# A change to a kernel

A Trainium2 kernel in raw Bass. Each change is traced through the code before it is run; then its result is given, and at the end why.

## The inputs

From the reference program:

~~~python
kernel_name = 'mk_conv_attn_hybrid_d2_conv_nhwc256_r4_9e0107'
~~~

The reference program's inputs, by name, type and shape:

~~~text
x: float32 [8, 56, 56, 64]
L0_conv_W1: float32 [32, 64, 4]
L0_conv_B1: float32 [32, 4]
L0_conv_G1: float32 [32, 4]
L0_conv_Be1: float32 [32, 4]
L0_conv_M1: float32 [32, 4]
L0_conv_V1: float32 [32, 4]
L0_conv_W2: float32 [32, 3, 3, 4, 4]
L0_conv_B2: float32 [32, 4]
L0_conv_G2: float32 [32, 4]
L0_conv_Be2: float32 [32, 4]
L0_conv_M2: float32 [32, 4]
L0_conv_V2: float32 [32, 4]
L0_conv_W3: float32 [32, 4, 64]
L0_conv_B3: float32 [32, 64]
L0_conv_G3: float32 [32, 64]
L0_conv_Be3: float32 [32, 64]
L0_conv_M3: float32 [32, 64]
L0_conv_V3: float32 [32, 64]
L1_attn_ln_gamma: float32 [64]
L1_attn_ln_beta: float32 [64]
L1_attn_f_in_proj_w: float32 [256, 64]
L1_attn_f_conv_w: float32 [128, 1, 4]
L1_attn_f_conv_b: float32 [128]
L1_attn_f_x_proj_w: float32 [48, 128]
L1_attn_f_dt_proj_w: float32 [128, 16]
L1_attn_f_dt_proj_b: float32 [128]
L1_attn_f_A_log: float32 [128, 16]
L1_attn_f_D: float32 [128]
L1_attn_f_out_proj_w: float32 [64, 128]
L1_attn_b_in_proj_w: float32 [256, 64]
L1_attn_b_conv_w: float32 [128, 1, 4]
L1_attn_b_conv_b: float32 [128]
L1_attn_b_x_proj_w: float32 [48, 128]
L1_attn_b_dt_proj_w: float32 [128, 16]
L1_attn_b_dt_proj_b: float32 [128]
L1_attn_b_A_log: float32 [128, 16]
L1_attn_b_D: float32 [128]
L1_attn_b_out_proj_w: float32 [64, 128]
L1_ffn_Wr: float32 [64, 8]
L1_ffn_br: float32 [8]
L1_ffn_ln_g: float32 [8, 64]
L1_ffn_ln_b: float32 [8, 64]
L1_ffn_W1: float32 [8, 64, 256]
L1_ffn_b1: float32 [8, 256]
L1_ffn_W2: float32 [8, 256, 64]
L1_ffn_b2: float32 [8, 64]
~~~

## The kernel

This version passes the check below. Parts that the changes do not touch are left out, as marked.

~~~python
import concourse.bass as bass
from concourse import mybir
from contextlib import ExitStack
F32 = mybir.dt.float32
BF16 = mybir.dt.bfloat16
ALU = mybir.AluOpType
ACT = mybir.ActivationFunctionType
AX = mybir.AxisListType
NB, HH, WW, C = 8, 56, 56, 64
TOK = HH * WW
ROWS = 8
CH = ROWS * WW
NCH = TOK // CH
# ... lines 14 to 19 left out
DI, DS, DR, TAPS = 128, 16, 16, 4
EX, HID = 8, 256
MT = EX * HID // 128
# ... lines 23 to 35 left out
STEPS = 2 * NCH
def build(nc, T):
    ctx = ExitStack()
    with ctx:
# ... lines 40 to 111 left out
        hs = sb("hs", [DI, 3, CH])
        cb = sb("cb", [DI, 3, CH])
        hc = sb("hc", [DI, 3, CH])
# ... lines 115 to 126 left out
        wb = hs
        xn32 = cb[0:C, :, :]
# ... lines 129 to 132 left out
        ps = [ctx.enter_context(nc.psum_tensor(f"ps{i}", [128, 512], F32)) for i in range(8)]
# ... lines 134 to 149 left out
        with nc.Block() as block:
# ... lines 151 to 178 left out
            def _(dve):
# ... lines 180 to 190 left out
                then(V.tensor_tensor(w2[:, :, :].rearrange("p t (a b) -> p t a b", b=PD),
                                     w2c[:, :, :].unsqueeze(2).to_broadcast(wide),
                                     quad_mask[:, :].unsqueeze(1).unsqueeze(3).to_broadcast(wide), ALU.mult))
                dve.wait_ge(s_pool, 5)
                then(V.tensor_tensor(bng[:, :], bng[:, :], bnv[:, :], ALU.mult))
                then(V.tensor_tensor(w3c[:, :], w3c[:, :], bng[:, 18:82], ALU.mult))
# ... lines 197 to 202 left out
                then(V.tensor_tensor(bnb[:, :], bnb[:, :], bng[:, 0:18], ALU.mult))
                then(V.tensor_tensor(bnb[:, :], bnb[:, :], bnbe[:, :], ALU.add))
                then(V.tensor_scalar(nb3[:, :], bnb[:, 2:18], -1.0, None, ALU.mult))
# ... lines 206 to 208 left out
                for d in range(2):
                    then(V.tensor_tensor(wx[d][:, :, :], wx[d][:, :, :], tapw[d][:, :, :], ALU.mult))
                dve.wait_ge(s_w3x, 16 * 6)
                wide = [96, ZT, 4, C]
                then(V.tensor_tensor(w3[:, :, :, :], w3x[:, :, :].unsqueeze(2).to_broadcast(wide),
                                     four_mask[:, :].unsqueeze(1).unsqueeze(3).to_broadcast(wide), ALU.mult))
                dve.wait_ge(s_act, 2)
                for d in range(2):
                    then(V.tensor_scalar(dvec[d][:, 3:3 + DS], dvec[d][:, 3:3 + DS], -1.0, None, ALU.mult))
# ... lines 218 to 221 left out
                for e in range(EX):
                    then(V.tensor_scalar(we1[:, 2 * e:2 * e + 2, :], we1[:, 2 * e:2 * e + 2, :],
                                         lng[:, e:e + 1], None, ALU.mult))
# ... lines 225 to 261 left out
        bb_ps, cb_ps, a_ok, cb_ok = sem("bb_ps"), sem("cb_ps"), sem("a_ok"), sem("cb_ok")
        bu_ok, h_ok, hc_ok, st_ok, y_acc = (sem(n) for n in ("bu_ok", "h_ok", "hc_ok", "st_ok", "y_acc"))
# ... lines 264 to 281 left out
        def norm_mean(link, src, i):
            V, st = nc.vector, stat[:, i]
            link(V.reduce_sum(st[:, 0, :], src, axis=AX.X))
            link(V.tensor_scalar(st[:, 0, :], st[:, 0, :], 1.0 / C, None, ALU.mult))
        def norm_var(link, src, xc, i):
            V, st = nc.vector, stat[:, i]
            link(V.tensor_tensor(xc, src, bc_last(st[:, 0, :], C), ALU.subtract))
            link(V.tensor_tensor(tmp[:, 2], xc, xc, ALU.mult))
            link(V.reduce_sum(st[:, 5, :], tmp[:, 2], axis=AX.X))
            link(V.tensor_scalar(st[:, 5, :], st[:, 5, :], 1.0 / C, None, ALU.mult))
            V.tensor_scalar(st[:, 1, :], st[:, 5, :], LN_EPS, None, ALU.add).then_inc(pw_req, 1)
        def norm_again(dve, link, i, pw_n):
            V, st = nc.vector, stat[:, i]
            dve.wait_ge(pw_done, pw_n + 1)
            link(V.tensor_tensor(st[:, 3, :], st[:, 5, :], st[:, 2, :], ALU.mult))
            link(V.tensor_tensor(st[:, 3, :], st[:, 3, :], st[:, 2, :], ALU.mult))
# ... lines 298 to 316 left out
        def keep_xT(c, bank):
            return nc.scalar.activation(xT[:, c % 2, :], bank[0:C, 0:CH], ACT.Copy)
# ... lines 319 to 365 left out
        with nc.Fori(0, NB) as img:
            with nc.Block() as block:
# ... lines 368 to 511 left out
                def _(act):
                    A = nc.scalar
# ... lines 514 to 521 left out
                    def evac_h2(c):
# ... lines 523 to 525 left out
                        A.activation(h2[:, c % 2, :], ps[2][:, 0:CH], ACT.Relu,
                                     bias=bnb[:, 1:2], scale=bng[:, 1:2])
                        A.activation(h2p[:, c % 2, 0, :], ps[2][:, 0:CH], ACT.Relu,
                                     bias=bnb[:, 1:2], scale=bng[:, 1:2]).then_inc(h2_p, 1)
                    def part(c, i):
                        act.wait_ge(h2_r, 2 * c + i)
                        A.activation(h2p[:, c % 2, i, :], sp[:, i, :], ACT.Copy).then_inc(h2_p, 1)
                    def evac_xn(c):
                        act.wait_ge(xn_ps, c + 1)
                        t0 = c * CH
                        A.activation(xn[0:C, 3 + t0:3 + t0 + CH], ps[0][0:C, 0:CH], ACT.Identity,
                                     bias=gb[:, 1:2], scale=gb[:, 0:1])
                        A.activation(xn[C:128, 2 + t0:2 + t0 + CH], ps[0][0:C, 0:CH], ACT.Identity,
                                     bias=gb[:, 1:2], scale=gb[:, 0:1]).then_inc(xn_sb, 1)
                    def rectify(c, m):
# ... lines 541 to 545 left out
                        A.activation(rz[:, (c * n + m) % 4, :], ps[4 + j % 4][:, 0:CH], ACT.Relu,
# ... lines 547 to 576 left out
                def _(dve):
# ... lines 578 to 599 left out
                    def tokens_out(c):
                        r, st = res[:, c * KT:(c + 1) * KT, :], stat[:, c % 2]
                        link(V.tensor_tensor(tmp[:, 1], tmp[:, 0], bc_last(st[:, 2, :], C), ALU.mult))
# ... lines 603 to 606 left out
                        V.tensor_tensor(xnt[:, c % 2, :, 0, :], tmp[:, 1], bc_last(st[:, 4, :], C), ALU.mult)\
# ... lines 608 to 635 left out
                        c, d, z = i // 4, (i // 2) % 2, i % 2
                        t0 = c * CH
                        if i >= 8:
                            pe.wait_ge(b_sb, i - 7)
                        bank = ps[i % 8][:, 0:CH]
                        if z:
                            nc.tensor.matmul(bank, wz[d][:, :], xn[0:C, t0 + 3:t0 + 3 + CH], start=True, stop=True)\
                                .then_inc(b_ps, 1)
                        else:
                            at = t0 + 3 * d
                            nc.tensor.matmul(bank, wx[d][:, 0, :], xn[:, at:at + CH], start=True, stop=False)
                            nc.tensor.matmul(bank, wx[d][:, 1, :], xn[:, at + 2:at + 2 + CH], start=False, stop=True)\
                                .then_inc(b_ps, 1)
                @block.scalar
                def _(act):
                    for i in range(2 * STEPS):
                        c, d, z = i // 4, (i // 2) % 2, i % 2
                        act.wait_ge(b_ps, i + 1)
                        if z:
                            nc.scalar.activation(zs[d][:, c * CH:(c + 1) * CH], ps[i % 8][:, 0:CH], ACT.Silu)\
                                .then_inc(b_sb, 1)
                        else:
                            nc.scalar.activation(u[d][:, c * CH:(c + 1) * CH], ps[i % 8][:, 0:CH], ACT.Silu,
                                                 bias=dvec[d][:, 0:1]).then_inc(b_sb, 1)
            def ucols(k):
                c = chunk_of(k)
                return u[k % 2][:, c * CH:(c + 1) * CH]
            POST_AT = 3
            with nc.Block() as block:
                @block.tensor
                def _(pe):
                    def prep_dt(k):
                        d = k % 2
                        if k >= 2:
                            pe.wait_ge(yz_ok, k - 1)
                        nc.tensor.matmul(ps[0][:, 0:CH], wdt[d][:, :], ucols(k), start=True, stop=True)\
                            .then_inc(dt_ps, 1)
                    def prep_bc(k):
                        d, c = k % 2, chunk_of(k)
                        if k:
                            pe.wait_ge(bcT_sb, k)
                        for j in range(KT):
                            last = nc.tensor.matmul(ps[1][0:TT, 32 * j:32 * j + 32],
                                                    u[d][:, c * CH + j * TT:c * CH + (j + 1) * TT], wbc[d][:, :],
                                                    start=True, stop=True)
                        last.then_inc(bc_ps, 1)
                    def prep_T(k):
                        pe.wait_ge(bc_tok, k + 1)
                        out = ps[1][0:96, 0:CH // 2].bitcast(BF16)
                        for j in range(KT):
                            last = nc.tensor.transpose(out[:, j * TT:(j + 1) * TT],
                                                       bct[:, j].rearrange("p a b -> p (a b)"), identb[0:TT, 0:TT])
                        last.then_inc(bcT_ps, 1)
                    def fold(g):
                        k, s = g // DS, g % DS
                        pe.wait_ge(hc_ok, g + 1)
                        if s == 0 and k >= 2:
                            pe.wait_ge(y_tok, k - 1)
                        bank = ps[2 if k % 2 == 0 else 7]
                        for j in range(KT):
                            last = nc.tensor.matmul(bank[0:TT, j * 128:(j + 1) * 128],
                                                    hc[:, g % 3, j * TT:(j + 1) * TT], ident[:, :], is_transpose=True,
                                                    start=(s == 0 and j == 0), stop=(s == DS - 1 and j == KT - 1),
                                                    skip_group_check=True)
                        last.then_inc(y_acc, 1)
                    def post(k):
                        pe.wait_ge(y_tok, k + 1)
                        if k + 1 < STEPS:
                            pe.wait_ge(dt_ok, k + 2)
                        for j in range(KT):
                            last = nc.tensor.transpose(ps[0][:, j * TT:(j + 1) * TT], ytok[:, j * 128:(j + 1) * 128],
                                                       ident[0:TT, 0:TT])
                        last.then_inc(yT_ps, 1)
                    prep_dt(0)
                    prep_bc(0)
                    prep_T(0)
                    G = STEPS * DS
                    for g in range(G):
                        k, s = g // DS, g % DS
                        if s == 0:
# ... lines 716 to 724 stand in the diff
                            fold(g - 3)
                        if s == POST_AT + 1 and k:
                            post(k - 1)
                        if s == 7 and k + 1 < STEPS:
                            prep_bc(k + 1)
                        if s == 8 and k + 1 < STEPS:
                            prep_dt(k + 1)
                        if s == 12 and k + 1 < STEPS:
                            prep_T(k + 1)
                    for g in range(G - 3, G):
                        fold(g)
                    post(STEPS - 1)
                @block.scalar
                def _(act):
                    A = nc.scalar
                    A.preload_act_table_set("natural_log_exp_and_others")
                    def soft_exp(k):
                        act.wait_ge(dt_x, k + 1)
                        A.activation(sp[:, 1, :], sp[:, 0, :], ACT.Exp).then_inc(dt_e, 1)
                    def soft_y(k):
                        act.wait_ge(dt_e, k + 1)
                        A.activation(sp[:, 2, :], sp[:, 1, :], ACT.Copy, bias=1.0).then_inc(dt_y, 1)
                    def soft_ln(k):
                        act.wait_ge(dt_y, k + 1)
                        A.activation(sp[:, 3, :], sp[:, 2, :], ACT.Ln).then_inc(dt_l, 1)
                    def copy_bc(k):
                        act.wait_ge(bcT_ps, k + 1)
                        A.activation(bc3[0:96, k % 2, :], ps[1][0:96, 0:CH // 2].bitcast(BF16), ACT.Copy)\
                            .then_inc(bcT_sb, 1)
                    soft_exp(0)
                    soft_y(0)
                    soft_ln(0)
                    copy_bc(0)
                    G = STEPS * DS
                    for g in range(G):
                        k, s = g // DS, g % DS
                        if s == 0:
                            act.wait_ge(dt_ok, k + 1)
                        if g >= 3:
# ... lines 764 to 773 stand in the diff
                                .then_inc(y_tok, 1)
                        if k + 1 < STEPS:
                            if s == 10:
                                soft_exp(k + 1)
                            if s == 11:
                                soft_y(k + 1)
                            if s == 12:
                                soft_ln(k + 1)
                            if s == 13:
                                copy_bc(k + 1)
                    act.wait_ge(y_acc, G)
                    A.activation(ytok[:, :], ps[2 if (STEPS - 1) % 2 == 0 else 7][0:TT, :], ACT.Copy)\
                        .then_inc(y_tok, 1)
                @block.vector
                def _(dve):
                    V = nc.vector
                    def soft_x(k):
                        dve.wait_ge(dt_ps, k + 1)
                        if k >= 2:
                            dve.wait_ge(gated, k - 1)
                        V.tensor_scalar(sp[:, 0, :], ps[0][:, 0:CH], dvec[k % 2][:, 1:2], DT_CLAMP, ALU.add, ALU.min)\
                            .then_inc(dt_x, 1)
                    def soft_rest(k):
                        dve.wait_ge(dt_y, k + 1)
                        V.scalar_tensor_tensor(sp[:, 1, :], sp[:, 2, :], -1.0, sp[:, 1, :], ALU.add, ALU.subtract)\
                            .then_inc(dt_r, 1)
                    def soft_max(k):
                        dve.wait_ge(dt_s, k + 1)
                        V.scalar_tensor_tensor(dtv[:, k % 2, :], ps[0][:, 0:CH], dvec[k % 2][:, 1:2], sp[:, 3, :],
                                               ALU.add, ALU.max).then_inc(dt_ok, 1)
                    def soft_sub(k):
                        dve.wait_ge(dt_l, k + 1)
                        dve.wait_ge(dt_r, k + 1)
                        V.tensor_tensor(sp[:, 3, :], sp[:, 3, :], sp[:, 1, :], ALU.subtract).then_inc(dt_s, 1)
                    def soft_u(k):
                        dve.wait_ge(dt_ok, k + 1)
                        V.tensor_tensor(dtu[:, k % 2, :], dtv[:, k % 2, :], ucols(k), ALU.mult).then_inc(dtu_ok, 1)
                    def split_bc(k, i):
                        if i == 0:
                            dve.wait_ge(bc_ps, k + 1)
                            if k:
                                dve.wait_ge(bcT_ps, k)
                        else:
                            dve.wait_ge(bc_part, 4 * k + i)
                        src = tile4(ps[1], 2 * DS)
                        if i == 0:
                            V.tensor_copy(bct[:, :, 0, :], src).then_inc(bc_part, 1)
                        elif i == 1:
                            V.tensor_tensor(bcr[:, :, :], src, bct[:, :, 0, :], ALU.subtract).then_inc(bc_part, 1)
                        elif i == 2:
                            V.tensor_copy(bct[:, :, 1, :], bcr[:, :, :]).then_inc(bc_part, 1)
                        elif i == 3:
                            V.tensor_tensor(bcr[:, :, :], bcr[:, :, :], bct[:, :, 1, :], ALU.subtract)\
                                .then_inc(bc_part, 1)
                        else:
                            V.tensor_copy(bct[:, :, 2, :], bcr[:, :, :]).then_inc(bc_tok, 1)
                    def y_plus_ud(k):
                        dve.wait_ge(yT_ps, k + 1)
                        V.scalar_tensor_tensor(sp[:, 0, :], ucols(k), dvec[k % 2][:, 2:3], ps[0][:, 0:CH],
                                               ALU.mult, ALU.add).then_inc(yz_ok, 1)
                    def bu(g):
                        k = g // DS
                        dve.wait_ge(bb_ps, g + 1)
                        if g % DS == 0:
                            dve.wait_ge(dtu_ok, k + 1)
                        if g >= 3:
                            dve.wait_ge(h_ok, g - 2)
                        V.tensor_tensor(dBu[:, g % 3, :], ps[3 + g % 2][:, 0:CH], dtu[:, k % 2, :], ALU.mult)\
                            .then_inc(bu_ok, 1)
                    def scan(g):
                        s, d = g % DS, (g // DS) % 2
# ... lines 845 to 855 stand in the diff
                        if s == 8:
                            soft_x(k)
                        if s == 9:
                            split_bc(k, 3)
                        if s == 11:
                            soft_rest(k)
                        if s == 12:
                            soft_sub(k)
                        if s == 13:
                            soft_max(k)
                        if s == 14:
                            soft_u(k)
                    def prepare_after(k, s):
                        if s == 7:
                            split_bc(k, 1)
                        if s == 8:
                            split_bc(k, 2)
                        if s == 9:
                            split_bc(k, 4)
                    V.memset(state[:, :, :], 0.0).then_inc(st0, 1)
                    dve.wait_ge(st0, 1)
                    soft_x(0)
                    for i in range(5):
                        split_bc(0, i)
                    soft_rest(0)
                    soft_sub(0)
                    soft_max(0)
                    soft_u(0)
                    G = STEPS * DS
                    bu(0)
                    for g in range(G):
# ... lines 887 to 892 stand in the diff
                            prepare_before(k + 1, s)
# ... lines 894 to 899 stand in the diff
                    P = nc.gpsimd
                    G = STEPS * DS
                    def gate(k):
                        c = chunk_of(k)
                        z = zs[k % 2][:, c * CH:(c + 1) * CH]
                        pool.wait_ge(yz_ok, k + 1)
                        P.tensor_tensor(z, z, sp[:, 0, :], ALU.mult).then_inc(gated, 1)
                    for g in range(G):
                        k, s, d = g // DS, g % DS, (g // DS) % 2
# ... lines 909 to 918 stand in the diff
            with nc.Block() as block:
                @block.tensor
                def _(pe):
                    def outp(c):
                        if c >= 4:
                            pe.wait_ge(o_rd, c - 3)
                        for j in range(KT):
                            t0 = c * CH + j * TT
                            for d in range(2):
                                last = nc.tensor.matmul(ps[3 + c % 4][0:TT, j * C:(j + 1) * C], zs[d][:, t0:t0 + TT],
                                                        wo[d][:, :], start=(d == 0), stop=(d == 1))
                        last.then_inc(o_ps, 1)
                    def tokens_T(c):
                        pe.wait_ge(d_tok, c + 1)
                        if c:
                            pe.wait_ge(dT_sb, c)
                            pe.wait_ge(dp_r, 2 * c - 1)
                        for j in range(KT):
                            last = nc.tensor.transpose(ps[2][:, j * TT:(j + 1) * TT],
                                                       xnt[:, c % 2, j].rearrange("p a b -> p (a b)"),
                                                       ident[0:TT, 0:TT])
                        last.then_inc(dT_ps, 1)
                    def logits(c):
                        pe.wait_ge(dT_sb, c + 1)
                        for j in range(KT):
                            last = nc.tensor.matmul(ps[7][0:TT, (c * KT + j) * EX:(c * KT + j + 1) * EX],
                                                    xn32[:, c % 2, j * TT:(j + 1) * TT], wr[:, :],
                                                    start=True, stop=True)
                        last.then_inc(lg_ps, 1)
                    for c in range(3):
                        outp(c)
                    for c in range(NCH):
                        tokens_T(c)
                        if c + 3 < NCH:
                            outp(c + 3)
                        logits(c)
                @block.scalar
                def _(act):
                    for c in range(NCH):
                        act.wait_ge(dT_ps, c + 1)
                        A = nc.scalar
                        cols = slice(c * CH, (c + 1) * CH)
                        A.activation(tok_parts[:, 0, cols], ps[2][:, 0:CH], ACT.Copy).then_inc(dp_a, 1)
                        A.activation(tok_parts[0:C, 1, cols], ps[2][0:C, 0:CH], ACT.Copy)
                        if c >= 2:
                            act.wait_ge(lg_ps, c - 1)
                        A.activation(xn32[:, c % 2, :], ps[2][0:C, 0:CH], ACT.Copy).then_inc(dT_sb, 1)
                        act.wait_ge(dp_r, 2 * c + 1)
                        A.activation(tok_parts[C:128, 0, cols], hc[C:128, 0, :], ACT.Copy).then_inc(dp_a, 1)
                        act.wait_ge(dp_r, 2 * c + 2)
                        A.activation(tok_parts[C:128, 1, cols], hc[C:128, 1, :], ACT.Copy).then_inc(dp_a, 1)
                @block.gpsimd
                def _(pool):
                    for c in range(NCH):
                        i = c % 2
                        pool.wait_ge(pw_req, 2 * NCH + 2 * c + 1)
                        nc.gpsimd.tensor_tensor(stat[:, i, 2, :], stat[:, i, 1, :], half_pow[0:TT, 0:KT], ALU.pow)\
                            .then_inc(pw_done, 1)
                        pool.wait_ge(pw_req, 2 * NCH + 2 * c + 2)
                        nc.gpsimd.tensor_tensor(stat[:, i, 4, :], stat[:, i, 3, :], half_pow[0:TT, 0:KT], ALU.pow)\
                            .then_inc(pw_done, 1)
                @block.vector
                def _(dve):
                    V = nc.vector
                    link = linker(dve, d_ch)
                    def residual(c):
                        r = res[:, c * KT:(c + 1) * KT, :]
                        dve.wait_ge(o_ps, c + 1)
                        V.tensor_tensor(r, tile4(ps[3 + c % 4], C), r, ALU.add).then_inc(o_rd, 1)
                        dve.wait_ge(o_rd, c + 1)
                        norm_mean(link, r, c % 2)
                    def normalised(c):
                        link(V.tensor_tensor(tmp[:, 1], tmp[:, 0], bc_last(stat[:, c % 2, 2, :], C), ALU.mult))
                    def tokens(c):
                        st = stat[:, c % 2]
                        dve.wait_ge(pw_done, 2 * NCH + 2 * c + 2)
                        if c >= 2:
                            dve.wait_ge(dT_ps, c - 1)
                        V.tensor_tensor(xnt[:, c % 2, :, 0, :], tmp[:, 1], bc_last(st[:, 4, :], C), ALU.mult)
                        V.tensor_tensor(xnt[:, c % 2, :, 1, :], tmp[:, 1], bc_last(st[:, 4, :], C), ALU.mult)\
                            .then_inc(d_tok, 1)
                        link(V.tensor_tensor(sq2[:, c * KT:(c + 1) * KT], st[:, 3, :], st[:, 4, :], ALU.mult))
                    def remainder_hi(c):
# ... lines 1002 to 1005 left out
                        V.tensor_tensor(hc[C:128, 0, :], ps[2][C:128, 0:CH], tok_parts[C:128, 0, cols], ALU.subtract)\
                            .then_inc(dp_r, 1)
                    def remainder_mid(c):
# ... lines 1009 to 1011 left out
                        V.tensor_tensor(hc[C:128, 1, :], hc[C:128, 0, :], tok_parts[C:128, 0, cols], ALU.subtract)\
# ... lines 1013 to 1042 left out
            with nc.Block() as block:
                G = NCH * MT
                @block.tensor
                def _(pe):
# ... lines 1047 to 1055 left out
                    def down(g):
                        P = g // 4
                        pe.wait_ge(g_ok, g + 2)
                        if g % 4 == 0 and P >= 2:
                            pe.wait_ge(ye_dve, P - 1)
                        for i in range(2):
                            m = ORDER[(g + i) % MT]
                            last = nc.tensor.matmul(ps[3 + P % 2][C * i:C * i + C, 0:CH], we2[:, m, :],
# ... lines 1064 to 1098 left out
                    for g in range(0, G, 2):
                        c, m = g // MT, g % MT
                        down(g)
                        if g + 4 < G:
# ... lines 1103 to 1105 left out
                        if g + 5 < G:
# ... lines 1107 to 1112 left out
                def _(act):
                    A = nc.scalar
                    def read_bank6(q):
                        what, of = BANK6[q][1:]
                        act.wait_ge(wb_ps, q + 1)
                        if what == "parts":
                            out = A.activation(wT[:, of % 2, :], ps[6][0:3 * EX, 0:CH // 2].bitcast(BF16), ACT.Copy)
                        elif what == "pair":
                            if of >= 3:
                                act.wait_ge(ye_dve, of - 2)
                            out = A.activation(wb[:, of % 3, :], ps[6][:, 0:CH], ACT.Copy)
# ... lines 1124 to 1128 left out
                    for g in range(G):
# ... lines 1130 to 1133 left out
                        A.activation(hg[:, g % 4, :], ps[UP[g % 4]][:, 0:CH], ACT.Gelu, bias=be1[:, m:m + 1])\
                            .then_inc(g_ok, 1)
                        if g == 3:
                            act.wait_ge(e_req, 1)
                            A.activation(l1[:, 4, :], l1[:, 3, :], ACT.Exp).then_inc(e_ok, 1)
# ... lines 1139 to 1143 left out
                def _(dve):
# ... lines 1145 to 1157 left out
                    link(V.tensor_tensor(L, ps[7][0:TT, 0:NT * EX].rearrange("p (n e) -> p n e", e=EX),
                                         bc_last(sq2[:, :], EX), ALU.mult))
                    link(V.tensor_tensor(L, L, br[:, :].unsqueeze(1).to_broadcast([TT, NT, EX]), ALU.add))
                    def top(src, sel, m):
                        link(V.reduce_max(m, src, axis=AX.X))
                        link(V.tensor_tensor(eq, src, bc_last(m, EX), ALU.is_equal))
                        link(V.tensor_tensor(cand, eq, rk, ALU.mult))
# ... lines 1165 to 1167 left out
                    link(V.scalar_tensor_tensor(t8, s1, -FAR, L, ALU.mult, ALU.add))
# ... lines 1169 to 1173 left out
                    link(V.tensor_tensor(l1[:, 6, :], l1[:, 4, :], l1[:, 5, :], ALU.mult))
                    link(V.tensor_tensor(s1, s1, bc_last(l1[:, 5, :], EX), ALU.mult))
                    link(V.tensor_tensor(s2, s2, bc_last(l1[:, 6, :], EX), ALU.mult))
# ... lines 1177 to 1182 left out
                    for P in range(NCH * PAIRS):
                        c, p = P // PAIRS, P % PAIRS
                        dve.wait_ge(dn, 2 * P + 2)
                        dve.wait_ge(wb_sb, read_out("pair", P))
# ... lines 1187 to 1189 left out
                        if p and P > 1:
                            dve.wait_ge(ye_sum, (PAIRS - 1) * c + p - 1)
                        V.scalar_tensor_tensor(y if p else total, ps[3 + P % 2][:, 0:CH], be2[:, p:p + 1],
                                               wb[:, P % 3, :], ALU.add, ALU.mult).then_inc(ye_dve, 1)
                        if p:
                            dve.wait_ge(ye_dve, P + 1)
# ... lines 1196 to 1225 left out
def _layouts(np, I):
# ... lines 1227 to 1244 left out
    L["bng"] = np.concatenate([wide("G"), rows("G")], axis=1)
# ... lines 1246 to 1290 left out
~~~

## The check

Each version is built for the chip and then run in the instruction-level simulator with its race detector on. The run must end, and the outputs must be finite and agree with the reference within bounds. A version can fail by a data race, a semaphore race, a deadlock, NaN or inf, wrong values, a read of memory that it has not written, or a refusal by the build. The simulator fills memory that was never written with NaN and refuses most reads of bytes that still belong to an earlier tile.

## Change 1, to the kernel above

~~~diff
--- before.py
+++ after.py
@@ -716,9 +716,10 @@
                             pe.wait_ge(bcT_sb, k + 1)
                         if g >= 2:
                             pe.wait_ge(bu_ok, g - 1)
-                            pe.wait_ge(cb_ok, g - 1)
                         nc.tensor.matmul(ps[3 + g % 2][:, 0:CH], pick[:, s, :], bc3[:, k % 2, :], start=True, stop=True)\
                             .then_inc(bb_ps, 1)
+                        if g >= 2:
+                            pe.wait_ge(hc_ok, g - 1)
                         nc.tensor.matmul(ps[5 + g % 2][:, 0:CH], pick[:, DS + s, :], bc3[:, k % 2, :],
                                          start=True, stop=True).then_inc(cb_ps, 1)
                         if g >= 3:
@@ -764,10 +765,6 @@
                             act.wait_ge(h_ok, g - 2)
                         A.activation(dA[:, g % 3, :], dtv[:, k % 2, :], ACT.Exp, scale=dvec[k % 2][:, 3 + s:4 + s])\
                             .then_inc(a_ok, 1)
-                        act.wait_ge(cb_ps, g + 1)
-                        if g >= 3:
-                            act.wait_ge(hc_ok, g - 2)
-                        A.activation(cb[:, g % 3, :], ps[5 + g % 2][:, 0:CH], ACT.Copy).then_inc(cb_ok, 1)
                         if s == POST_AT and k:
                             act.wait_ge(y_acc, DS * k)
                             A.activation(ytok[:, :], ps[2 if (k - 1) % 2 == 0 else 7][0:TT, :], ACT.Copy)\
@@ -845,11 +842,18 @@
                         dve.wait_ge(bu_ok, g + 1)
                         dve.wait_ge(a_ok, g + 1)
                         if g >= 3:
-                            dve.wait_ge(hc_ok, g - 2)
+                            dve.wait_ge(st_ok, g - 2)
                         if g >= 2 * DS:
                             dve.wait_ge(st_ok, g - 2 * DS + 1)
                         V.tensor_tensor_scan(rev(hs[:, g % 3, :], d), rev(dA[:, g % 3, :], d), rev(dBu[:, g % 3, :], d),
                                              state[:, d, s:s + 1], ALU.mult, ALU.add).then_inc(h_ok, 1)
+                    def by_c(g):
+                        dve.wait_ge(h_ok, g + 1)
+                        dve.wait_ge(cb_ps, g + 1)
+                        if g >= 3:
+                            dve.wait_ge(y_acc, g - 2)
+                        V.tensor_tensor(hc[:, g % 3, :], ps[5 + g % 2][:, 0:CH], hs[:, g % 3, :], ALU.mult)\
+                            .then_inc(hc_ok, 1)
                     def prepare_before(k, s):
                         if s == 7:
                             split_bc(k, 0)
@@ -887,6 +891,8 @@
                         k, s = g // DS, g % DS
                         if g + 1 < G:
                             bu(g + 1)
+                        if g:
+                            by_c(g - 1)
                         if s == POST_AT + 3 and k:
                             y_plus_ud(k - 1)
                         if k + 1 < STEPS:
@@ -894,6 +900,7 @@
                         scan(g)
                         if k + 1 < STEPS:
                             prepare_after(k + 1, s)
+                    by_c(G - 1)
                     y_plus_ud(STEPS - 1)
                 @block.gpsimd
                 def _(pool):
@@ -909,10 +916,6 @@
                         pool.wait_ge(h_ok, g + 1)
                         at = 0 if d else CH - 1
                         P.tensor_copy(state[:, d, s:s + 1], hs[:, g % 3, at:at + 1]).then_inc(st_ok, 1)
-                        pool.wait_ge(cb_ok, g + 1)
-                        if g >= 3:
-                            pool.wait_ge(y_acc, g - 2)
-                        P.tensor_tensor(hc[:, g % 3, :], hs[:, g % 3, :], cb[:, g % 3, :], ALU.mult).then_inc(hc_ok, 1)
                         if s == POST_AT + 3 and k:
                             gate(k - 1)
                     gate(STEPS - 1)
~~~

### Trace

1. The diff, in order.
 - PE: `pe.wait_ge(cb_ok, g - 1)` goes. A wait `hc_ok >= g - 1` stands between the bb matmul (bank 3+g%2) and the cb matmul (bank 5+g%2).
 - ACT: the copy of bank 5+g%2 into `cb[:, g%3]` goes, with its waits on `cb_ps` and `hc_ok` and its `cb_ok` increment.
 - DVE `scan`: the wait `hc_ok >= g-2` becomes `st_ok >= g-2`.
 - DVE: new `by_c(g)` multiplies bank 5+g%2 by `hs[:, g%3]` into `hc[:, g%3]`, with waits on `h_ok`, `cb_ps`, `y_acc` and an increment of `hc_ok`.
 - DVE loop: `by_c(g - 1)` follows `bu(g + 1)`; `by_c(G - 1)` follows the loop.
 - Pool: the product goes, with its waits on `cb_ok` and `y_acc`.

2. PE hunk, bank 5+g%2. Can cb(g) overwrite a bank still being read? At g=0 and g=1, banks 5 and 6 are fresh; their earlier users are in a previous block. At g=2 the wait is `hc_ok >= 1`, met by by_c(0), the reader of bank 5. At g=37 it is `hc_ok >= 36`, met by by_c(35), which read bank 6. At the last trip, G-1, it is G-2, met by by_c(G-3), of the same parity. The sole printed incrementer of `hc_ok` is now `by_c` on one queue. The other parity's bank may be read by DVE while PE writes this one. The Trainium skill's PSUM page says that accesses to different banks run clean, so no bank conflict arises.

3. The bb matmul no longer follows a `cb_ok` wait. Does it lose something? It writes bank 3+g%2, read by bu(g-2); `bu_ok >= g-1` remains and covers exactly that. Its input `bc3[:, k%2]` is guarded by `bcT_sb >= k+1` at s=0. `copy_bc(k+1)` writes the other half of `bc3`, and that half's readers, the matmuls of step k-1, precede `prep_T(k+1)`, whose `bcT_ps` ACT awaits. The tensor-engine page of the Trainium skill says matmuls complete in program order, so this holds.

4. ACT hunk. Which orders went away with the removed waits? The dA write keeps `act.wait_ge(h_ok, g - 2)`, which is scan(g-3), the last reader of `dA[:, g%3]`. `dtv[:, k%2]` is overwritten by soft_max(k+2) in step k+1 at s=13, after scans that waited `a_ok` for every dA of step k. The `ytok` write at s=4 waits `y_acc >= 16k`; the last of those folds follows post(k-2) on PE, so the previous readers are finished. `soft_exp`, `soft_y`, `soft_ln` and `copy_bc` all have their own waits. None relied on `cb_ps` or `hc_ok`.

5. `scan` hunk, slot g%3 of `hs`. Readers of the old contents, scan(g-3), are Pool's state copy(g-3) and by_c(g-3). At g=3, `st_ok >= 1` means copy(0) is done; at g=40, `st_ok >= 38` means copy(37) is done. For by_c(g-3) there is no direct semaphore wait in `scan`. Is it complete? In iteration g, bu(g+1) waited `bb_ps >= g+2`. PE issued bb(g+1) after cb(g), which waited `hc_ok >= g-1`, so by_c(g-2) had completed, and by_c(g-3) before it. At g=3: bb(4) follows the wait `hc_ok >= 2`. In the last iteration, G-1, bu is skipped, but iteration G-2 awaited bb(G-1), issued after PE's wait `hc_ok >= G-3`, covering by_c(G-4), exactly the reader needed. The write is ordered.

6. State. `scan(g)` for g>=32 also waits `st_ok >= g-31`, so state from copy(g-32) has arrived: g=32 needs 1. Pool writes `state[:, d, s]` only after `h_ok >= g+1`, thus after the scan that read it. Pool now has only this copy and `gate` in the loop; each keeps its wait. Slot order on Pool is untouched.

7. `by_c` operands. In0 is fp32 PSUM, in1 is SBUF `hs`, output is SBUF `hc`; all start at partition 0. The PSUM page of the Trainium skill allows a VectorE instruction one PSUM tensor input, and there is one here. The multiply is the same product Pool formed from the copied bank. `hs[:, g%3]` is a same-engine read-after-write, which the vector page says the drain does not make safe; `dve.wait_ge(h_ok, g + 1)` closes it. `cb_ps >= g+1` proves the bank is written.

8. Slot g%3 of `hc`. Can by_c(g) overwrite data that fold has yet to transpose? by_c(3) waits `y_acc >= 1`: fold(0) done. by_c(37) waits 35: fold(34). by_c(G-1) waits G-3: fold(G-4). The fold's increment sits on its last transpose and PE completes in order. `fold(g)` itself waits `hc_ok >= g+1`, so it never reads early.

9. Deadlock: does DVE wait on PE while PE waits on a later by_c? DVE iteration g blocks first in bu(g+1), needing bb(g+1). Before that PE must pass cb(g), needing by_c(g-2) from DVE iteration g-1, and fold(g-3), needing by_c(g-3) from iteration g-2. Both are past. By_c(g-1) then needs `cb_ps >= g`, scan(g-1), and fold(g-4), which PE ran in iteration g-1. First trips: bu(0), bu(1) need bb(0), bb(1), free of `hc_ok`; iteration 1 needs bb(2), free of it too, since cb(1) does not wait; by_c(0) then frees cb(2).

10. Step boundaries. At g=16k+5 PE runs post(k-1), needing `y_tok >= k` from ACT at s=4, which needs `y_acc >= 16k`; fold(16k-1) ran at PE trip 16k+2. Its by_c came in DVE iteration 16k. `y_plus_ud` at s=6 and `prep_dt` at s=8 follow in that order. `prep_bc` at s=7 and `split_bc` agree as PE reaches bb of s=8 only after issuing `prep_bc`. `soft_x` at s=8 needs the gate, which Pool issues at s=6 after scan 6.

11. Tail. PE's last folds need `hc_ok` up to G. By_c(G-2) is in iteration G-1 and by_c(G-1) after the loop, before `y_plus_ud(STEPS - 1)`, which needs post, which needs ACT's `y_acc >= G`. The chain runs forward.

12. The buffer `cb` is no longer written here. Its printed alias `xn32` is written by ACT in the next block before `dT_sb`, and `logits` awaits that, so no unwritten bytes are read there. The semaphore handling between images lies in left-out lines; the reused semaphores reach the same totals as before, and `cb_ok` has no printed wait left.

13. Forecast: all traced accesses are ordered and the wait graph moves forward. The riskiest new access is scan(g) overwriting `hs[:, g%3]` behind by_c(g-3), closed by `pe.wait_ge(hc_ok, g - 1)` through bu's `bb_ps` wait. The version should pass.

Verdict before the run: it passes the check (chance of passing: 90 in 100).

### Result

The version passed the check. It also gave the right result on a Trainium2 chip.

## Why change 1 passed

A near version deadlocked:

~~~text
DeadlockException: Deadlock detected!
simulate(): machine quiescent with 34 timeline(s) still parked — deadlock:
  core 0 I-2181: parked on SemWait { wait: SyncWait { sync_type: semaphore, id: 161, ant_name: Some("hc_ok"), wait_mode: sem_ge_imm, wait_value: Some(1), wait_reg: None }, receive_overhead_ns: 29 }
  core 0 I-4468: parked on SemWait { wait: SyncWait { sync_type: semaphore, id: 160, ant_name: Some("h_ok"), wait_mode: sem_ge_imm, wait_value: Some(2), wait_reg: None }, receive_overhead_ns: 8 }
[cut]
~~~

From that version to this one:

~~~diff
--- before.py
+++ after.py
@@ -717,7 +717,8 @@
                         if g >= 2:
                             pe.wait_ge(bu_ok, g - 1)
-                            pe.wait_ge(hc_ok, g - 1)
                         nc.tensor.matmul(ps[3 + g % 2][:, 0:CH], pick[:, s, :], bc3[:, k % 2, :], start=True, stop=True)\
                             .then_inc(bb_ps, 1)
+                        if g >= 2:
+                            pe.wait_ge(hc_ok, g - 1)
                         nc.tensor.matmul(ps[5 + g % 2][:, 0:CH], pick[:, DS + s, :], bc3[:, k % 2, :],
                                          start=True, stop=True).then_inc(cb_ps, 1)
~~~

The order most easily broken is PE's reuse of the `cb` banks against the order of work in the DVE loop. Iteration 1 runs `bu(2)` before `by_c(0)`. `bu(2)` waits `bb_ps` >= 3, so the third bb matmul must not depend on `by_c(0)`.

Here it does not: `pe.wait_ge(hc_ok, g - 1)` stands after the bb matmul and holds the cb matmul and what follows it in the queue. At g=2 PE issues bb(2), then waits for `hc_ok` 1. DVE finishes `bu(2)`, runs `by_c(0)`, and cb(2) may overwrite bank 5. The same line also orders scan(g) behind `by_c(g-3)`, since bb(g+1) comes after cb(g).

In the near version that wait stood before the bb matmul. PE stopped at g=2 for `hc_ok` 1, which is the message's `wait_value: Some(1)`. DVE stayed in `bu(2)`, ahead of the increment PE needed. Scan(1) comes later in that iteration, so `h_ok` stayed at 1. The parked wait for 2 is likely Pool's state copy at g=1 or ACT's `dA` wait at g=4; the message does not name the engine.

The deciding rule comes from the code: a wait placed ahead of an instruction in a queue also holds the instructions behind it.

The trace in hindsight. The forecast was right. Step 9 decided it: it runs iteration 1 and finds bb(2) free of `hc_ok`, which is exactly what the near version lacked. Step 5 rightly finds the order for `hs` through the same wait.

Step 4 is false in "write at s=4": `POST_AT = 3`, so ACT copies `ytok` at s=3. Step 10 is false in "At g=16k+5 PE runs post(k-1)": `s == POST_AT + 1` gives 16k+4. It is false again in "from ACT at s=4", which is s=3. The dependencies still hold with these values.

The run settles the doubts about deadlock and `hs` reuse. Step 12 rested on left-out lines for the semaphores between images; the pass shows no fault there.

To carry over. When a product moves onto a queue that also consumes another matmul's result, check that the new bank-reuse wait does not stand ahead of the matmul which that queue needs first. Run the first trip on which the wait is active by hand.
